# A change to a kernel

A Trainium2 kernel in raw Bass. Each change is traced through the code before it is run; then its result is given, and at the end why.

## The inputs

From the reference program:

~~~python
kernel_name = 'mk_gps_d1_gnn_r8_85d112'
~~~

The reference program's inputs, by name, type and shape:

~~~text
x: float32 [1250, 1024]
src: int32 [40000]
dst: int32 [40000]
L0_gnn_rms_w: float32 [1024]
L0_gnn_W_down: float32 [1024, 256]
L0_gnn_Wl: float32 [256, 256]
L0_gnn_Wr: float32 [256, 256]
L0_gnn_att: float32 [4, 64]
L0_gnn_W_up: float32 [256, 1024]
L0_mix_Wq: float32 [1024, 1024]
L0_mix_bq: float32 [1024]
L0_mix_Wk: float32 [1024, 1024]
L0_mix_bk: float32 [1024]
L0_mix_Wv: float32 [1024, 1024]
L0_mix_bv: float32 [1024]
L0_mix_Wo: float32 [1024, 1024]
L0_mix_bo: float32 [1024]
L0_ffn_gate_w: float32 [512, 1024]
L0_ffn_up_w: float32 [512, 1024]
L0_ffn_down_w: float32 [1024, 512]
L0_ffn_s_in: float32 [1]
L0_ffn_s_in_down: float32 [1]
~~~

## The kernel

This version passes the check below. Parts that the changes do not touch are left out, as marked.

~~~python
from contextlib import ExitStack
import concourse.bass as bass
from concourse import mybir
ALU = mybir.AluOpType
ACT = mybir.ActivationFunctionType
AX = mybir.AxisListType
F32 = mybir.dt.float32
I32 = mybir.dt.int32
BF16 = mybir.dt.bfloat16
F32R = mybir.dt.float32r
ds = bass.ds
N, D = 1250, 1024
E = 40000
HID, HEADS = 256, 4
DH = HID // HEADS
FF = 512
P = 128
KC = D // P
C = 125
NC = N // C
EC = E // C
TE = 128
NT = -(-E // TE)
ROWS = NT + 3
GP = 4
NPAIR = -(-(NT + NC - 1) // GP) * GP
NG = NPAIR // GP
# ... lines 28 to 34 stand in the diff
BIG = 1.0e30
PAD_DST = 4000.0
EXPM = 0x7F800000
SLOPE = 0.2
# ... lines 39 to 42 left out
class Steps:
    def __init__(self, eng, sem):
        self.eng, self.sem, self.base, self.n = eng, sem, 0, 0
    def mark(self, ins):
        self.n += 1
        ins.then_inc(self.sem, 1)
        return self.base + self.n
    def wait(self, value=None):
        self.eng.wait_ge(self.sem, self.base + self.n if value is None else value)
    def do(self, ins):
        self.mark(ins)
        self.wait()
def allocate(nc, ctx):
    k = Tensors()
    def sb(name, shape, dt=F32):
        return ctx.enter_context(nc.sbuf_tensor(name, shape, dt))
    k.src_list = nc.dram_tensor("src_list", (ROWS, TE), I32, kind="Internal").ap()
    k.dst_list = nc.dram_tensor("dst_list", (ROWS, TE), I32, kind="Internal").ap()
# ... lines 61 to 68 stand in the diff
    k.xr_parts = parts[0:C, :].bitcast(F32R).rearrange("p (c s w) -> p c s w", c=NC, s=2)
# ... lines 70 to 74 left out
    k.key_t = sb("key_t", [P, PB, TE])
    k.chunk_row = sb("chunk_row", [1, PB * P], I32)
    k.score = sb("score", [P, PB * P, HEADS])
    k.kv = sb("kv", [P, PANELS + 1, P])
    k.att_b = sb("att_b", [P, HID])
# ... lines 80 to 86 stand in the diff
    return k
def allocate_late(nc, ctx, k):
    def sb(name, shape, dt=F32):
        return ctx.enter_context(nc.sbuf_tensor(name, shape, dt))
# ... lines 91 to 94 left out
    k.gnn_t = sb("gnn_t", [P, 2, N])
def prepare(nc, a, k):
# ... lines 97 to 103 stand in the diff
        def ps(name, shape, dt=F32, ctx=ctx):
# ... lines 105 to 111 stand in the diff
        stats = S("stats", [C, NC, 2, 6])
        mean_var = S("mean_var", [C, NC, 2])
        sm = S("sm", [C, 8, NC])
        rstd = S("rstd", [C, NC])
        rn = S("rn", [C, NC])
        xd = S("xd", [C, 2, HID])
        xd_t = S("xd_t", [P, 2, 2, C])
# ... lines 119 to 125 stand in the diff
        o.dst_i = S("dst_i", [C, EC], I32)
# ... lines 127 to 136 stand in the diff
        o.pos_f = k.key_t[0:C, :, :].rearrange("p a b -> p (a b)")[:, 0:EC]
        o.count = k.parts[0:C, 0:N]
        o.base = k.parts[0:C, N:2 * N]
        o.first = k.parts[0:C, 2 * N:3 * N]
        o.hit = k.parts[0:C, 3 * N:4 * N]
        o.before = S("before", [C, C])
        o.one_c = S("one_c", [C, P])
        scratch = S("scratch", [C, EC])
# ... lines 145 to 148 left out
        chunk_125 = S("chunk_125", [P, PB])
# ... lines 150 to 154 left out
        rows_d = S("rows_d", [P, PB, TE], I32)
        rows_s = S("rows_s", [P, PB, TE], I32)
        rows_df = S("rows_df", [P, PB, TE])
        rows_sf = S("rows_sf", [P, PB, TE])
# ... lines 159 to 165 stand in the diff
        ps_lr = ps("ps_lr", [P, 512], ctx=ctx)
        ps_c = ps("ps_c", [P, 512], ctx=ctx)
        ps_down = ps_d, ps_c
# ... lines 169 to 182 left out
        s_w = sem("s_w", ctx)
        s_x = [sem(f"s_x{c}", ctx) for c in range(NC)]
        s_const = sem("s_const", ctx)
        s_list = sem("s_list", ctx)
# ... lines 187 to 191 left out
        s_sq = sem("s_sq", ctx)
        s_root = sem("s_root", ctx)
# ... lines 194 to 200 stand in the diff
        s_xdts = sem("s_xdts", ctx)
# ... lines 202 to 204 left out
        s_hi = sem("s_hi", ctx)
# ... lines 206 to 211 stand in the diff
        s_rows = sem("s_rows", ctx)
        s_local = sem("s_local", ctx)
# ... lines 214 to 216 left out
        with nc.Block() as block:
            @block.sync
            def _(sp):
                dst1 = a["dst"].rearrange("(a e) -> a e", a=1)
                sp.dma_start(o.dst_i[:, :], a["dst"].rearrange("(p t) -> p t", p=C)).then_inc(s_dsti, 16)
                sp.dma_start(o.next_i[0:C - 1, :], a["dst"][1:E - EC + 1].rearrange("(p t) -> p t", t=EC)).then_inc(s_dsti, 16)
                sp.dma_start(o.next_i[C - 1:C, 0:EC - 1], dst1[:, E - EC + 1:E]).then_inc(s_dsti, 16)
                sp.dma_start(o.next_i[C - 1:C, EC - 1:EC], dst1[:, E - 1:E]).then_inc(s_dsti, 16)
                sp.dma_start(o.src_i[:, :], a["src"].rearrange("(p t) -> p t", p=C)).then_inc(s_src, 16)
# ... lines 226 to 244 stand in the diff
                nc.gpsimd.memset(pad_i[:, 0, :], 0).then_inc(s_pad, 1)
                nc.gpsimd.memset(pad_i[:, 1, :], int(PAD_DST)).then_inc(s_pad, 1)
# ... lines 247 to 284 left out
            def _(v):
# ... lines 286 to 293 stand in the diff
                v.tensor_copy(o.unsorted[:, :], ps_c[:, 0:1]).then_inc(s_flag, 1)
                for c in range(NC - 1):
                    q.do(v.tensor_scalar(scratch[:, :], o.dst_f[:, :], float(C * (c + 1)), None, ALU.is_lt, ALU.add,
                                         accum_out=counts[:, c:c + 1]))
                v.wait_ge(s_flag, 1)
                with v.If(v.value_load(o.unsorted[0:1, 0:1]) > 0):
# ... lines 300 to 319 left out
                    with v.Fori(0, EC) as t:
# ... lines 321 to 324 left out
                        q.do(v.scalar_tensor_tensor(out=o.base, in0=o.node_row, scalar=o.dst_f[:, ds(t, 1)], in1=o.base,
                                                    op0=ALU.is_equal, op1=ALU.add))
                    v.tensor_copy(o.pos_i[:, :], o.pos_f).then_inc(s_pos, 1)
# ... lines 328 to 333 stand in the diff
                sp.dma_start(chunk_row[:, :], chunk_list.rearrange("(a b) p -> a (b p)", a=1)).then_inc(s_crow, 16)
                sp.wait_ge(s_local, 1)
                sp.dma_start(local_rows.rearrange("(b p) t -> p b t", b=PB), local_b[:, :, :]).then_inc(s_crow, 16)
# ... lines 337 to 345 left out
            def _(pool):
                g = Steps(pool, s_g)
                g.do(nc.gpsimd.memset(ident[:, :], 0.0))
                g.do(nc.gpsimd.affine_select(out=ident[:, :], in_=ident[:, :], compare_op=ALU.not_equal, fill=1.0,
                                             base=0, pattern=[[-1, P]], channel_multiplier=1))
# ... lines 351 to 366 left out
                for c in range(NC):
                    pool.wait_ge(s_hi, c + 1)
                    nc.gpsimd.tensor_tensor(xr_parts[:, c, 1, :], xr[:, c % 2, :], xr_parts[:, c, 0, :].bitcast(F32),
                                            ALU.subtract).then_inc(s_parts, 1)
            @block.tensor
            def _(pe):
                pe.wait_ge(s_const, 6)
                pe.matmul(ps_c[:, 0:NC - 1], ones[0:C, :], counts[:, :], start=True, stop=True).then_inc(s_cntp, 1)
# ... lines 375 to 395 stand in the diff
                    if c:
# ... lines 397 to 407 left out
                for i in range(NC + 3):
                    for lag, stage in enumerate((transposes, down, xd_transposes, left_right)):
# ... lines 410 to 435 stand in the diff
                def copy_xdt(c):
# ... lines 437 to 439 left out
                    act.activation(xd_t[:, c % 2, :, :], ps_s[:, 0:2 * C].rearrange("p (k n) -> p k n", k=2), ACT.Copy).then_inc(s_xdts, 1)
                def copy_lr(c):
# ... lines 442 to 445 left out
                    act.activation(xl_keep[:, c, 0:HID], ps_lr[0:C, 0:HID], ACT.Copy)
                    act.activation(xr[:, c % 2, :], ps_lr[0:C, HID:], ACT.Copy).then_inc(s_xlr, 1)
# ... lines 448 to 453 stand in the diff
            @block.vector
            def _(v):
# ... lines 456 to 466 left out
                q.do(v.tensor_scalar(tile_i[:, :], tile_of[:, :], float(ROWS - 1), None, ALU.min))
                v.sem_inc(s_tile, 1)
# ... lines 469 to 522 stand in the diff
                    q.do(v.tensor_tensor(zsum[:, :], xl, xr[:, c % 2, :], ALU.add))
                    q.mark(v.tensor_reduce(xl_keep[:, c, HID:XW], prod[:, :].rearrange("p (a b) -> p a b", b=DH), AX.X, ALU.add))
                    q.do(v.scalar_tensor_tensor(out=zsum[:, :], in0=zsum[:, :], scalar=-1.0, in1=zsum[:, :], op0=ALU.mult, op1=ALU.max))
                    v.sem_inc(s_rowx, 1)
# ... lines 527 to 532 stand in the diff
def weight_rows(a):
    return [a["L0_ffn_gate_w"].rearrange("o (b i) -> (o b) i", b=2),
            a["L0_ffn_up_w"].rearrange("o (b i) -> (o b) i", b=2),
# ... lines 536 to 542 stand in the diff
    wv_dram = a["L0_mix_Wv"].rearrange("(k p) o -> p k o", p=P)
    local_flat = local_rows.rearrange("(a r) t -> a (r t)", a=1)
    MS = 5
    BATCH = [(0, 4), (4, 4), (8, 2)]
    with ExitStack() as ctx:
        def sb(name, shape, dt=F32):
            return ctx.enter_context(nc.sbuf_tensor("score_" + name, shape, dt))
        def ps(name, shape):
            return ctx.enter_context(nc.psum_tensor("score_" + name, shape, F32))
        def sem(name):
            return ctx.enter_context(nc.semaphore("score_" + name))
        idx_now = sb("idx_now", [P, 2, SLOTS * GP], I32)
        gath = sb("gath", [P, SLOTS, GP, XW])
        zb = sb("zb", [P, 2, GP * HID])
# ... lines 557 to 571 stand in the diff
        s_gath = [sem(f"s_gath{i}") for i in range(SLOTS)]
# ... lines 573 to 575 left out
# ... lines 576 to 583 stand in the diff
        s_phi = sem("s_phi")
        s_vt = sem("s_vt")
        s_t = sem("s_t")
        s_tfree = sem("s_tfree")
        s_wt = sem("s_wt")
        s_wm = sem("s_wm")
# ... lines 590 to 593 left out
        with nc.Block() as block:
            @block.sync
            def _(sp):
                def local(g, s, j):
# ... lines 598 to 618 stand in the diff
                nc.gpsimd.memset(k_rows[:, :, :], 0.0).then_inc(s_init, 1)
                def indices(j, half):
# ... lines 621 to 644 left out
            def _(pe):
# ... lines 646 to 652 left out
                def target_rows(g, u, cs):
                    pe.wait_ge(s_mt, g + 3)
                    pe.wait_ge(s_z, g + 1)
                    for q in range(GP):
                        for part in range(2):
                            m = pe.matmul(ps_x[:, u, q // 2, (q % 2) * HID:(q % 2 + 1) * HID],
                                          mask_t[:, u, q * TE:(q + 1) * TE],
# ... lines 660 to 666 stand in the diff
                        use = first_use + tile
# ... lines 668 to 677 stand in the diff
                def rows_of(j, i, src, batch):
                    lo, count = BATCH[batch]
                    pe.wait_ge(s_tfree, 7 * j + i + 1)
                    for c in range(count):
                        t = pe.transpose(ps_t[0:C, c * P:(c + 1) * P], src[:, (lo + c) * C:(lo + c + 1) * C], ident[:, :])
                    t.then_inc(s_t, 1)
                def kv_product(j):
# ... lines 685 to 687 left out
                    m.then_inc(s_t, 1)
                pe.wait_ge(s_init, 2)
                with pe.Fori(0, NJ) as j:
# ... lines 691 to 714 stand in the diff
                    rows_of(NJ, i, v_t, i)
                kv_product(NJ)
            @block.scalar
            def _(act):
                act.sem_inc(s_mfree, 2)
                act.sem_inc(s_vt, 1)
                act.sem_inc(s_tfree, 1)
                act.wait_ge(s_init, 2)
# ... lines 723 to 735 stand in the diff
                def v_tile(j, tile):
                    lo, width = TILES[tile]
                    act.wait_ge(s_mix, 6 * j + 10 + tile)
                    act.nop().then_inc(s_tick, 1)
                    act.activation(v_t[:, lo:lo + width], ps_m[:, (3 + tile) % 2, 0:width], ACT.Identity,
                                   bias=bias_qkv[:, 2, ds(j, 1)]).then_inc(s_vt, 1)
                    act.wait_ge(s_vt, 3 * j + tile + 2)
                    act.sem_inc(s_mfree, 1)
                def rows_copy(j, i, dst, batch):
                    lo, count = BATCH[batch]
                    act.wait_ge(s_t, 7 * j + i + 2)
                    act.activation(dst[:, lo:lo + count, :], ps_t[0:C, 0:count * P].rearrange("p (c f) -> p c f", c=count),
                                   ACT.Copy).then_inc(s_tfree, 1)
                def kv_copy(j):
                    act.wait_ge(s_t, 7 * j + 5)
# ... lines 751 to 756 stand in the diff
                        if 1 <= s <= 3:
# ... lines 758 to 769 stand in the diff
                kv_copy(NJ)
            @block.vector
            def _(v):
                v.sem_inc(s_mt, 2)
                v.sem_inc(s_z, 2)
# ... lines 775 to 790 left out
                def reduce(g, s):
# ... lines 792 to 795 left out
                    v.tensor_tensor(k.score[:, ds(g * GP, GP), :], e16[:, :].rearrange("p (q h) -> p q h", q=GP),
                                    gath[:, s % SLOTS, :, HID:XW], ALU.add).then_inc(s_sc, 1)
# ... lines 798 to 807 stand in the diff
                with v.Fori(0, NJ) as j:
                    own.base, own.n = j * (2 * PERJ), 0
# ... lines 810 to 823 stand in the diff
                v.wait_ge(s_sc, NG + 5)
def maxima(nc, a, k):
    key = k.key_t
    with ExitStack() as ctx:
        def sb(name, shape, dt=F32):
            return ctx.enter_context(nc.sbuf_tensor("max_" + name, shape, dt))
        def ps(name, shape):
            return ctx.enter_context(nc.psum_tensor("max_" + name, shape, F32))
        def sem(name):
            return ctx.enter_context(nc.semaphore("max_" + name))
# ... lines 834 to 853 left out
        s_tr = sem("s_tr")
# ... lines 855 to 861 left out
        flat = lambda t: t.rearrange("p a b -> p (a b)")
        with nc.Block() as block:
# ... lines 864 to 869 stand in the diff
# ... lines 870 to 872 left out
                t.then_inc(s_tr, 1)
# ... lines 874 to 984 left out
        q.do(v.tensor_reduce(amax, blocks(x), AX.X, ALU.max, apply_absolute_value=True))
# ... lines 986 to 1009 left out
def aggregate(nc, a, k, s_late):
    w_rows = weight_rows(a)
    wq_dram = a["L0_mix_Wq"].rearrange("(k p) o -> p k o", p=P)
    xn_t, attn_t, ident = k.xn_t, k.big, k.ident
    sums_flat = k.sums.rearrange("p i w -> p (i w)")
    MS = 3
    Q_USE, A_USE, W_USE = (0, 1, 3), (2, 4, 6), (5, 7)
    with ExitStack() as ctx:
        def sb(name, shape, dt=F32):
            return ctx.enter_context(nc.sbuf_tensor("agg_" + name, shape, dt))
        def ps(name, shape):
            return ctx.enter_context(nc.psum_tensor("agg_" + name, shape, F32))
        def sem(name):
            return ctx.enter_context(nc.semaphore("agg_" + name))
        idx_now = sb("idx_now", [P, 2, SLOTS * GP], I32)
        gath = sb("gath", [P, SLOTS, GP, XW])
# ... lines 1026 to 1032 stand in the diff
        amax = sb("amax", [P, 32])
# ... lines 1034 to 1039 left out
        ps_m = ps("ps_m", [P, 2, 512])
# ... lines 1041 to 1049 left out
        s_mix = sem("s_mix")
        s_mfree = sem("s_mfree")
        s_qe = sem("s_qe")
        s_phi = sem("s_phi")
        s_kvn = sem("s_kvn")
        s_wt = sem("s_wt")
        s_xq = sem("s_xq")
        s_all = sem("s_all")
        s_wm = sem("s_wm")
# ... lines 1059 to 1147 left out
                def panel_slice(j, s):
                    cs = None
                    for m in range(MS * s, min(MS * s + MS, 3 * KC)):
                        tile, kk = m // KC, m % KC
                        lo, width = TILES[tile]
                        use = Q_USE[tile]
                        if m == 2 * KC:
                            attention(j, 0)
                        if kk == 0:
                            pe.wait_ge(s_mfree, 8 * j + use + 1)
                        mm = pe.matmul(ps_m[:, use % 2, 0:width], wq[:, kk, :], xn_t[:, kk, lo:lo + width],
                                       start=(kk == 0), stop=(kk == KC - 1))
                        if kk == KC - 1:
                            mm.then_inc(s_mix, 1)
                        if m == 0:
                            cs = chunks_of(j * PERJ)
                    return cs
# ... lines 1165 to 1335 left out
        def sb(name, shape, dt=F32):
            return ctx.enter_context(nc.sbuf_tensor("fin_" + name, shape, dt))
        def ps(name, shape, dt=F32):
            return ctx.enter_context(nc.psum_tensor("fin_" + name, shape, dt))
        def sem(name):
            return ctx.enter_context(nc.semaphore("fin_" + name))
# ... lines 1342 to 1357 left out
        stats = sb("stats", [C, 2, 6])
# ... lines 1359 to 1366 left out
        s_w = sem("s_w")
        s_x = [sem(f"s_xin{i}") for i in range(2)]
# ... lines 1369 to 1371 left out
        s_sq = sem("s_sq")
        s_root = sem("s_root")
# ... lines 1374 to 1383 left out
        s_t = sem("s_t")
# ... lines 1385 to 1579 left out
~~~

## The check

Each version is built for the chip and then run in the instruction-level simulator with its race detector on. The run must end, and the outputs must be finite and agree with the reference within bounds. A version can fail by a data race, a semaphore race, a deadlock, NaN or inf, wrong values, a read of memory that it has not written, or a refusal by the build. The simulator fills memory that was never written with NaN and refuses most reads of bytes that still belong to an earlier tile.

## Change 1, to the kernel above

~~~diff
--- before.py
+++ after.py
@@ -28,7 +28,7 @@
 PB = 3
 XW = HID + HEADS
 PANELS = D // P
-TILES = [(0, 417), (417, 417), (834, 416)]
+TILES = [(0, 418), (418, 416), (834, 416)]
 SLOTS = 5
 PERJ = 10
 NJ = (NG - 1) // PERJ
@@ -61,8 +61,12 @@
     k.xl_rows = nc.dram_tensor("xl_rows", (N, XW), F32, kind="Internal").ap()
     k.local_rows = nc.dram_tensor("local_rows", (PB * P, TE), BF16, kind="Internal").ap()
     k.chunk_list = nc.dram_tensor("chunk_list", (PB, P), I32, kind="Internal").ap()
+    base = -(-nc.sbuf_base // 32) * 32
+    assert 4 * KC * N % 32 == 0
     k.xn_t = sb("xn_t", [P, KC, N])
-    k.big = sb("big", [P, NC * D])
+    k.big = sb("big", [P, KC * N])
+    k.x_hi = nc.alloc_sbuf_tensor_at("x_hi", [P, KC, N], F32R, offset=base)
+    k.x_lo = nc.alloc_sbuf_tensor_at("x_lo", [P, KC, N], F32R, offset=base + 4 * KC * N)
     k.ident = sb("ident", [P, P])
     k.ident_b = sb("ident_b", [P, P], BF16)
     parts = k.parts = sb("parts", [P, NC * 2 * HID])
@@ -80,7 +84,6 @@
     k.w_max = sb("w_max", [P, NJ, 3])
     k.bias_qkv = sb("bias_qkv", [P, 3, KC])
     k.part_iota = sb("part_iota", [P, 1])
-    k.x_all = k.big[0:C, 0:NC * D].rearrange("p (c f) -> p c f", c=NC)
     k.wo = k.xn_t[:, :, 0:D]
     k.w_tile = k.score[:, :, :].rearrange("p (a i) h -> p a (i h)", a=3)
     k.work = parts[:, PB * P * EXTW:PB * P * EXTW + 3 * 512].rearrange("p (a i) -> p a i", a=3)
@@ -97,7 +100,7 @@
     xn_t, big, ident, ident_b, xr_parts, xl_keep = k.xn_t, k.big, k.ident, k.ident_b, k.xr_parts, k.xl_keep
     self_score, src_idx, dst_local, key_t, chunk_row, att_b = k.self_score, k.src_idx, k.dst_local, k.key_t, k.chunk_row, k.att_b
     kv, bias_qkv, part_iota, src_list, dst_list, xl_rows = k.kv, k.bias_qkv, k.part_iota, k.src_list, k.dst_list, k.xl_rows
-    local_rows, chunk_list, x_all = k.local_rows, k.chunk_list, k.x_all
+    local_rows, chunk_list, x_hi, x_lo = k.local_rows, k.chunk_list, k.x_hi, k.x_lo
     with ExitStack() as ctx:
         def S(name, shape, dt=F32):
             return ctx.enter_context(nc.sbuf_tensor(name, shape, dt))
@@ -105,7 +108,12 @@
             return ctx.enter_context(nc.psum_tensor(name, shape, dt))
         def sem(name, ctx=ctx):
             return ctx.enter_context(nc.semaphore(name))
+        XB = 5
+        x_rows = S("x_rows", [C, XB, D])
+        wd_at = -(-nc.sbuf_base // 32) * 32
         wd = S("wd", [P, KC, HID])
+        wd_lo = nc.alloc_sbuf_tensor_at("wd_lo", [P, KC, HID], F32R, offset=wd_at)
+        wd_hi = S("wd_hi", [P, KC, HID], F32R)
         wlr = S("wlr", [P, 2, 2 * HID])
         rms_col = S("rms_col", [P, KC])
         ones = S("ones", [P, P])
@@ -119,7 +127,6 @@
         xr = S("xr", [C, 2, HID])
         prod = S("prod", [C, HID])
         att06 = S("att06", [P, HID])
-        att_raw = S("att_raw", [P, HID])
         zsum = S("zsum", [C, HID])
         zred = S("zred", [C, HEADS])
         o = Tensors()
@@ -127,10 +134,9 @@
         o.src_i = S("src_i", [C, EC], I32)
         o.next_i = S("next_i", [C, EC], I32)
         o.dst_f = S("dst_f", [C, EC])
-        o.next_f = S("next_f", [C, EC])
         o.bad = S("bad", [C, 1])
         o.unsorted = S("unsorted", [P, 1], I32)
-        o.pos_i = S("pos_i", [C, EC], I32)
+        o.pos_i = o.next_i
         o.pos_now = S("pos_now", [C, 1], I32)
         o.val_now = S("val_now", [C, 2], I32)
         o.node_row = k.score[0:C, :, :].rearrange("p i h -> p (i h)")[:, 0:N]
@@ -159,7 +165,8 @@
         local_t = S("local_t", [P, PB, TE])
         local_b = S("local_b", [P, PB, TE], BF16)
         valid = S("valid", [P, PB, TE])
-        pad_i = S("pad_i", [1, 2, 512], I32)
+        PAD = 64
+        pad_i = S("pad_i", [1, 2, PAD], I32)
         ps_t = ps("ps_t", [P, 2, 2, 512], ctx=ctx)
         ps_d = ps("ps_d", [P, 512], ctx=ctx)
         ps_s = ps("ps_s", [P, 512], ctx=ctx)
@@ -194,7 +201,10 @@
         s_norm = sem("s_norm", ctx)
         s_tr = sem("s_tr", ctx)
         s_xt = sem("s_xt", ctx)
+        s_lo = sem("s_lo", ctx)
         s_wd = sem("s_wd", ctx)
+        s_wdh = sem("s_wdh", ctx)
+        s_wdl = sem("s_wdl", ctx)
         s_down = sem("s_down", ctx)
         s_xd = sem("s_xd", ctx)
         s_xdt = sem("s_xdt", ctx)
@@ -206,6 +216,7 @@
         s_parts = sem("s_parts", ctx)
         s_store = [sem(f"s_store{i}", ctx) for i in range(2)]
         s_rn = sem("s_rn", ctx)
+        s_att = sem("s_att", ctx)
         s_cnt = sem("s_cnt", ctx)
         s_cntp = sem("s_cntp", ctx)
         s_tile = sem("s_tile", ctx)
@@ -226,19 +237,20 @@
                 for lst, name in ((src_list, "src"), (dst_list, "dst")):
                     flat = lst.rearrange("r t -> (r t)")
                     sp.dma_start(flat[0:E].rearrange("(p t) -> p t", p=C), a[name].rearrange("(p t) -> p t", p=C)).then_inc(s_list, 16)
-                for c in range(NC):
-                    sp.dma_start(x_all[:, c, :], a["x"][C * c:C * c + C, :]).then_inc(s_x[c], 16)
+                for c in range(XB):
+                    sp.dma_start(x_rows[:, c, :], a["x"][C * c:C * c + C, :]).then_inc(s_x[c], 16)
                 sp.dma_start(wd[:, :, :], a["L0_gnn_W_down"].rearrange("(k p) n -> p k n", p=P)).then_inc(s_w, 16)
                 sp.dma_start(wlr[:, :, 0:HID], a["L0_gnn_Wl"].rearrange("(k p) n -> p k n", p=P)).then_inc(s_w, 16)
                 sp.dma_start(wlr[:, :, HID:], a["L0_gnn_Wr"].rearrange("(k p) n -> p k n", p=P)).then_inc(s_w, 16)
                 sp.dma_start(rms_col[:, :], a["L0_gnn_rms_w"].rearrange("(k p) -> p k", p=P), allow_slow_non_contiguous=True).then_inc(s_w, 16)
-                sp.dma_start(att_raw[:, :], a["L0_gnn_att"].rearrange("(a h) d -> a (h d)", a=1).to_broadcast([P, HID])).then_inc(s_w, 16)
+                sp.dma_start(att06[:, :], a["L0_gnn_att"].rearrange("(a h) d -> a (h d)", a=1).to_broadcast([P, HID])).then_inc(s_w, 16)
                 for i, name in enumerate(("L0_mix_bq", "L0_mix_bk", "L0_mix_bv")):
                     sp.dma_start(bias_qkv[:, i, :], a[name].rearrange("(k p) -> p k", p=P), allow_slow_non_contiguous=True).then_inc(s_w, 16)
                 sp.wait_ge(s_pad, 2)
                 for i, lst in enumerate((src_list, dst_list)):
                     flat = lst.rearrange("(a r) t -> a (r t)", a=1)
-                    sp.dma_start(flat[:, E:ROWS * TE], pad_i[:, i, 0:ROWS * TE - E]).then_inc(s_list, 16)
+                    sp.dma_start(flat[:, E:ROWS * TE].rearrange("a (n w) -> a n w", w=PAD),
+                                 pad_i[:, i:i + 1, :].to_broadcast([1, (ROWS * TE - E) // PAD, PAD])).then_inc(s_list, 16)
             @block.gpsimd
             def _(pool):
                 g = Steps(pool, s_now)
@@ -286,8 +298,8 @@
                 q = Steps(v, s_ov)
                 v.wait_ge(s_dsti, 64)
                 q.mark(v.tensor_copy(o.dst_f[:, :], o.dst_i[:, :]))
-                q.do(v.tensor_copy(o.next_f[:, :], o.next_i[:, :]))
-                q.do(v.tensor_tensor(scratch[:, :], o.next_f[:, :], o.dst_f[:, :], ALU.is_lt))
+                q.do(v.tensor_copy(scratch[:, :], o.next_i[:, :]))
+                q.do(v.tensor_tensor(scratch[:, :], scratch[:, :], o.dst_f[:, :], ALU.is_lt))
                 v.tensor_reduce(o.bad[:, :], scratch[:, :], AX.X, ALU.add).then_inc(s_bad, 1)
                 v.wait_ge(s_sum, 1)
                 v.wait_ge(s_bad, 1)
@@ -328,6 +340,9 @@
         with nc.Block() as block:
             @block.sync
             def _(sp):
+                for c in range(XB, NC):
+                    sp.wait_ge(s_tr, c - XB + 1)
+                    sp.dma_start(x_rows[:, c % XB, :], a["x"][C * c:C * c + C, :]).then_inc(s_x[c], 16)
                 sp.wait_ge(s_tile, 2)
                 sp.dma_start(chunk_list.rearrange("b p -> p b"), chunk_i[:, :], allow_slow_non_contiguous=True).then_inc(s_crow, 16)
                 sp.wait_ge(s_crow, 16)
@@ -375,21 +390,26 @@
                 def transposes(c):
                     pe.wait_ge(s_norm, c + 1)
                     if c >= 2:
-                        pe.wait_ge(s_xt, c - 1)
+                        pe.wait_ge(s_lo, c - 1)
                     for kk in range(KC):
                         t = pe.transpose(ps_t[:, c % 2, kk // 4, (kk % 4) * C:(kk % 4) * C + C],
-                                         x_all[:, c, kk * P:(kk + 1) * P], ident[0:C, 0:C])
+                                         x_rows[:, c % XB, kk * P:(kk + 1) * P], ident[0:C, 0:C])
                     t.then_inc(s_tr, 1)
                 def down(c):
-                    pe.wait_ge(s_xt, c + 1)
+                    pe.wait_ge(s_lo, c + 1)
                     if c == 0:
                         pe.wait_ge(s_wd, KC)
+                        pe.wait_ge(s_wdh, 1)
+                        pe.wait_ge(s_wdl, 1)
                         pe.wait_ge(s_w, 16 * 8)
                     if c >= 2:
                         pe.wait_ge(s_xd, c - 1)
                     for kk in range(KC):
-                        t = pe.matmul(ps_down[c % 2][0:C, 0:HID], xn_t[:, kk, C * c:C * c + C], wd[:, kk, :],
-                                      start=(kk == 0), stop=(kk == KC - 1))
+                        nodes = slice(C * c, C * c + C)
+                        pe.matmul(ps_down[c % 2][0:C, 0:HID], x_hi[:, kk, nodes], wd_hi[:, kk, :], start=(kk == 0), stop=False)
+                        pe.matmul(ps_down[c % 2][0:C, 0:HID], x_lo[:, kk, nodes], wd_hi[:, kk, :], start=False, stop=False)
+                        t = pe.matmul(ps_down[c % 2][0:C, 0:HID], x_hi[:, kk, nodes], wd_lo[:, kk, :],
+                                      start=False, stop=(kk == KC - 1))
                     t.then_inc(s_down, 1)
                 def xd_transposes(c):
                     pe.wait_ge(s_xd, c + 1)
@@ -410,26 +430,32 @@
                         if 0 <= i - lag < NC:
                             stage(i - lag)
                 pe.wait_ge(s_local, 2)
-                pe.wait_ge(s_xt, NC)
+                pe.wait_ge(s_lo, NC)
                 for i, t3 in enumerate((rows_sf, local_t)):
                     for b in range(PB):
                         t = pe.transpose(ps_t[:, i, 0, b * P:(b + 1) * P], t3[:, b, :], ident[:, :])
                 t.then_inc(s_lt, 1)
             @block.scalar
             def _(act):
-                for i in range(2):
-                    act.wait_ge(s_sq, i + 1)
-                    act.activation(sm[:, 2 * i + 1, :], sm[:, 2 * i, :], ACT.Sqrt).then_inc(s_root, 1)
+                def roots(half):
+                    cs = slice(half * XB, half * XB + XB)
+                    for i in range(2):
+                        act.wait_ge(s_sq, 2 * half + i + 1)
+                        act.activation(sm[:, 2 * i + 1, cs], sm[:, 2 * i, cs], ACT.Sqrt).then_inc(s_root, 1)
+                roots(0)
                 def copy_xt(c):
                     act.wait_ge(s_tr, c + 1)
                     for h in range(2):
-                        t = act.activation(xn_t[:, 4 * h:4 * h + 4, C * c:C * c + C],
+                        t = act.activation(x_hi[:, 4 * h:4 * h + 4, C * c:C * c + C],
                                            ps_t[:, c % 2, h, 0:4 * C].rearrange("p (k n) -> p k n", k=4), ACT.Copy)
                     t.then_inc(s_xt, 1)
+                    if c == 0:
+                        act.wait_ge(s_wd, KC)
+                        act.activation(wd_hi[:, :, :], wd[:, :, :], ACT.Copy).then_inc(s_wdh, 1)
                 def copy_xd(c):
                     act.wait_ge(s_down, c + 1)
-                    if c == 0:
-                        act.wait_ge(s_rn, 1)
+                    if c % XB == 0:
+                        act.wait_ge(s_rn, c // XB + 1)
                     if c >= 2:
                         act.wait_ge(s_xdt, c - 1)
                     act.activation(xd[:, c % 2, :], ps_down[c % 2][0:C, 0:HID], ACT.Copy, scale=rn[:, c:c + 1]).then_inc(s_xd, 1)
@@ -448,6 +474,8 @@
                     act.wait_ge(s_xlr, c + 1)
                     act.activation(xr_parts[:, c, 0, :], xr[:, c % 2, :], ACT.Copy).then_inc(s_hi, 1)
                 for i in range(NC + 3):
+                    if i == XB - 1:
+                        roots(1)
                     for lag, stage in enumerate((copy_xt, copy_xd, copy_xdt, copy_lr)):
                         if 0 <= i - lag < NC:
                             stage(i - lag)
@@ -469,54 +497,44 @@
                 q.do(v.tensor_copy(chunk_i[:, :], chunk_of[:, :]))
                 v.sem_inc(s_tile, 1)
                 q.do(v.tensor_scalar(chunk_125[:, :], chunk_of[:, :], float(C), None, ALU.mult))
-                for c in range(NC):
-                    v.wait_ge(s_x[c], 16)
+                def statistics(half):
+                    cs = slice(half * XB, half * XB + XB)
+                    def inv_root(i, dst):
+                        v.sem_inc(s_sq, 1)
+                        v.wait_ge(s_root, 2 * half + i + 1)
+                        q.do(v.reciprocal(sm[:, 4, cs], sm[:, 2 * i + 1, cs]))
+                        q.do(v.tensor_tensor(sm[:, 5, cs], sm[:, 4, cs], sm[:, 4, cs], ALU.mult))
+                        q.do(v.tensor_tensor(sm[:, 6, cs], sm[:, 5, cs], sm[:, 2 * i, cs], ALU.mult))
+                        q.do(v.tensor_scalar(sm[:, 7, cs], sm[:, 6, cs], -0.5, 1.5, ALU.mult, ALU.add))
+                        q.do(v.tensor_tensor(dst, sm[:, 4, cs], sm[:, 7, cs], ALU.mult))
+                    for c in range(half * XB, half * XB + XB):
+                        v.wait_ge(s_x[c], 16)
+                        for h in range(2):
+                            q.mark(v.bn_stats(stats[:, c, h, :], x_rows[:, c % XB, h * 512:(h + 1) * 512]))
+                    q.wait()
+                    for c in range(half * XB, half * XB + XB):
+                        q.mark(v.bn_aggr(mean_var[:, c, :], stats[:, c, :, :].rearrange("p a b -> p (a b)")))
+                    q.wait()
+                    q.do(v.tensor_scalar(sm[:, 0, cs], mean_var[:, cs, 1], 1e-5, None, ALU.add))
+                    inv_root(0, rstd[:, cs])
+                    q.do(v.tensor_tensor(sm[:, 5, cs], rstd[:, cs], rstd[:, cs], ALU.mult))
+                    q.do(v.tensor_tensor(sm[:, 6, cs], sm[:, 5, cs], mean_var[:, cs, 1], ALU.mult))
+                    q.do(v.tensor_scalar(sm[:, 2, cs], sm[:, 6, cs], 1e-6, None, ALU.add))
+                    for c in range(half * XB, half * XB + 2):
+                        normalise(c)
+                    inv_root(1, rn[:, cs])
+                    v.sem_inc(s_rn, 1)
+                def normalise(c):
+                    v.tensor_scalar(x_rows[:, c % XB, :], x_rows[:, c % XB, :], mean_var[:, c, 0:1], rstd[:, c:c + 1],
+                                    ALU.subtract, ALU.mult).then_inc(s_norm, 1)
+                def low_part(c):
+                    v.wait_ge(s_xt, c + 1)
                     for h in range(2):
-                        q.mark(v.bn_stats(stats[:, c, h, :], x_all[:, c, h * 512:(h + 1) * 512]))
-                q.wait()
-                for c in range(NC):
-                    q.mark(v.bn_aggr(mean_var[:, c, :], stats[:, c, :, :].rearrange("p a b -> p (a b)")))
-                q.wait()
-                def inv_root(i, dst):
-                    v.sem_inc(s_sq, 1)
-                    v.wait_ge(s_root, i + 1)
-                    q.do(v.reciprocal(sm[:, 4, :], sm[:, 2 * i + 1, :]))
-                    q.do(v.tensor_tensor(sm[:, 5, :], sm[:, 4, :], sm[:, 4, :], ALU.mult))
-                    q.do(v.tensor_tensor(sm[:, 6, :], sm[:, 5, :], sm[:, 2 * i, :], ALU.mult))
-                    q.do(v.tensor_scalar(sm[:, 7, :], sm[:, 6, :], -0.5, 1.5, ALU.mult, ALU.add))
-                    q.do(v.tensor_tensor(dst, sm[:, 4, :], sm[:, 7, :], ALU.mult))
-                q.do(v.tensor_scalar(sm[:, 0, :], mean_var[:, :, 1], 1e-5, None, ALU.add))
-                inv_root(0, rstd[:, :])
-                q.do(v.tensor_tensor(sm[:, 5, :], rstd[:, :], rstd[:, :], ALU.mult))
-                q.do(v.tensor_tensor(sm[:, 6, :], sm[:, 5, :], mean_var[:, :, 1], ALU.mult))
-                q.do(v.tensor_scalar(sm[:, 2, :], sm[:, 6, :], 1e-6, None, ALU.add))
-                for c in range(2):
-                    v.tensor_scalar(x_all[:, c, :], x_all[:, c, :], mean_var[:, c, 0:1], rstd[:, c:c + 1],
-                                    ALU.subtract, ALU.mult).then_inc(s_norm, 1)
-                v.wait_ge(s_w, 16 * 8)
-                v.tensor_scalar(att_b[:, :], att_raw[:, :], (1.0 - SLOPE) / 2, None, ALU.mult)
-                q.do(v.tensor_scalar(att06[:, :], att_raw[:, :], (1.0 + SLOPE) / 2, None, ALU.mult))
-                for kk in range(KC):
-                    v.tensor_scalar(wd[:, kk, :], wd[:, kk, :], rms_col[:, kk:kk + 1], None, ALU.mult).then_inc(s_wd, 1)
-                inv_root(1, rn[:, :])
-                v.sem_inc(s_rn, 1)
-                for c in range(2, NC):
-                    v.tensor_scalar(x_all[:, c, :], x_all[:, c, :], mean_var[:, c, 0:1], rstd[:, c:c + 1],
-                                    ALU.subtract, ALU.mult).then_inc(s_norm, 1)
-                v.wait_ge(s_rows, 16 * 6)
-                q.mark(v.tensor_copy(rows_sf[:, :, :], rows_s[:, :, :]))
-                q.do(v.tensor_copy(rows_df[:, :, :], rows_d[:, :, :]))
-                for b in range(PB):
-                    q.mark(v.tensor_scalar(local_t[:, b, :], rows_df[:, b, :], chunk_125[:, b:b + 1], None, ALU.subtract))
-                q.wait()
-                q.do(v.tensor_copy(local_b[:, :, :], local_t[:, :, :]))
-                v.sem_inc(s_local, 2)
-                q.do(v.tensor_scalar(valid[:, :, :], local_t[:, :, :], 0.0, None, ALU.is_ge))
-                q.do(v.scalar_tensor_tensor(out=valid[:, :, :], in0=local_t[:, :, :], scalar=float(C), in1=valid[:, :, :],
-                                            op0=ALU.is_lt, op1=ALU.mult))
-                q.do(v.scalar_tensor_tensor(out=key_t[:, :, :], in0=rows_df[:, :, :], scalar=1.0, in1=valid[:, :, :],
-                                            op0=ALU.add, op1=ALU.mult))
-                for c in range(NC):
+                        part = slice(4 * h, 4 * h + 4), slice(C * c, C * c + C)
+                        t = v.tensor_tensor(x_lo[:, part[0], part[1]], ps_t[:, c % 2, h, 0:4 * C].rearrange("p (k n) -> p k n", k=4),
+                                            x_hi[:, part[0], part[1]].bitcast(F32), ALU.subtract)
+                    t.then_inc(s_lo, 1)
+                def tables(c):
                     xl = xl_keep[:, c, 0:HID]
                     v.wait_ge(s_xlr, c + 1)
                     q.mark(v.tensor_tensor(prod[:, :], xl, att06[0:C, :], ALU.mult))
@@ -527,6 +545,47 @@
                     q.do(v.tensor_tensor(zsum[:, :], zsum[:, :], att_b[0:C, :], ALU.mult))
                     q.do(v.tensor_reduce(zred[:, :], zsum[:, :].rearrange("p (a b) -> p a b", b=DH), AX.X, ALU.add))
                     q.do(v.tensor_tensor(self_score[:, c, :], zred[:, :], xl_keep[:, c, HID:XW], ALU.add))
+                def pair_lists():
+                    v.wait_ge(s_rows, 16 * 6)
+                    q.mark(v.tensor_copy(rows_sf[:, :, :], rows_s[:, :, :]))
+                    q.do(v.tensor_copy(rows_df[:, :, :], rows_d[:, :, :]))
+                    for b in range(PB):
+                        q.mark(v.tensor_scalar(local_t[:, b, :], rows_df[:, b, :], chunk_125[:, b:b + 1], None, ALU.subtract))
+                    q.wait()
+                    q.do(v.tensor_copy(local_b[:, :, :], local_t[:, :, :]))
+                    v.sem_inc(s_local, 2)
+                    q.do(v.tensor_scalar(valid[:, :, :], local_t[:, :, :], 0.0, None, ALU.is_ge))
+                    q.do(v.scalar_tensor_tensor(out=valid[:, :, :], in0=local_t[:, :, :], scalar=float(C), in1=valid[:, :, :],
+                                                op0=ALU.is_lt, op1=ALU.mult))
+                    q.do(v.scalar_tensor_tensor(out=key_t[:, :, :], in0=rows_df[:, :, :], scalar=1.0, in1=valid[:, :, :],
+                                                op0=ALU.add, op1=ALU.mult))
+                statistics(0)
+                v.wait_ge(s_w, 16 * 8)
+                v.tensor_scalar(att_b[:, :], att06[:, :], (1.0 - SLOPE) / 2, None, ALU.mult).then_inc(s_att, 1)
+                v.wait_ge(s_att, 1)
+                q.do(v.tensor_scalar(att06[:, :], att06[:, :], (1.0 + SLOPE) / 2, None, ALU.mult))
+                for kk in range(KC):
+                    v.tensor_scalar(wd[:, kk, :], wd[:, kk, :], rms_col[:, kk:kk + 1], None, ALU.mult).then_inc(s_wd, 1)
+                for c in range(2, XB):
+                    normalise(c)
+                low_part(0)
+                v.wait_ge(s_wdh, 1)
+                v.tensor_tensor(wd_lo[:, :, :], wd[:, :, :], wd_hi[:, :, :].bitcast(F32), ALU.subtract).then_inc(s_wdl, 1)
+                low_part(1)
+                low_part(2)
+                low_part(3)
+                statistics(1)
+                low_part(4)
+                tables(0)
+                tables(1)
+                for c in range(XB, NC + 3):
+                    if c + 2 < NC:
+                        normalise(c + 2)
+                    if c < NC:
+                        low_part(c)
+                    tables(c - 3)
+                    if c == XB:
+                        pair_lists()
                 v.wait_ge(s_lt, 1)
                 q.mark(v.tensor_copy(src_idx[:, :], ps_t[:, 0, 0, 0:PB * P]))
                 q.do(v.tensor_copy(dst_local[:, :], ps_t[:, 1, 0, 0:PB * P]))
@@ -536,7 +595,7 @@
             a["L0_ffn_down_w"]]
 def score(nc, a, k):
     chunk_row, xr_parts, src_idx, xl_rows, local_rows = k.chunk_row, k.xr_parts, k.src_idx, k.xl_rows, k.local_rows
-    xn_t, kv, bias_qkv, att_b, ident = k.xn_t, k.kv, k.bias_qkv, k.att_b, k.ident
+    x_hi, x_lo, kv, bias_qkv, att_b, ident = k.x_hi, k.x_lo, k.kv, k.bias_qkv, k.att_b, k.ident
     xr_flat = xr_parts.rearrange("p c s w -> p (c s w)")
     w_rows = weight_rows(a)
     wk_dram = a["L0_mix_Wk"].rearrange("(k p) o -> p k o", p=P)
@@ -557,15 +616,15 @@
         e16 = sb("e16", [P, GP * HEADS])
         local_bc = sb("local_bc", [C, 2, GP * TE], BF16)
         mask_t = sb("mask_t", [C, 2, GP * TE], F32R)
-        wk = sb("wk", [P, KC, P])
-        wv = sb("wv", [P, KC, P])
-        k_exp = sb("k_exp", [P, 417])
-        k_relu = sb("k_relu", [P, 417])
+        w_raw = sb("w_raw", [P, KC, P])
+        w_hi = sb("w_hi", [P, KC, P], F32R)
+        w_lo = sb("w_lo", [P, KC, P], F32R)
+        k_exp = sb("k_exp", [P, TILES[0][1]])
         k_t = sb("k_t", [P, N])
         v_t = sb("v_t", [P, N])
         k_rows = sb("k_rows", [C, NC, P])
         v_rows = sb("v_rows", [C, NC, P])
-        w_tile = sb("w_tile", [P, 3, 512])
+        w_tile = sb("w_tile", [P, 512])
         ps_x = ps("ps_x", [P, 2, 2, 512])
         ps_m = ps("ps_m", [P, 2, 512])
         ps_t = ps("ps_t", [P, 512])
@@ -576,8 +635,10 @@
         s_z = sem("s_z")
         s_abs = sem("s_abs")
         s_sc = sem("s_sc")
-        s_wk = sem("s_wk")
-        s_wv = sem("s_wv")
+        s_raw = sem("s_raw")
+        s_whi = sem("s_whi")
+        s_wlo = sem("s_wlo")
+        s_wfree = sem("s_wfree")
         s_mix = sem("s_mix")
         s_mfree = sem("s_mfree")
         s_ke = sem("s_ke")
@@ -598,21 +659,23 @@
                     sp.wait_ge(s_mt, g + 1)
                     sp.dma_start(local_bc[:, s % 2, :], local_flat[:, ds(g * (GP * TE), GP * TE)].to_broadcast([C, GP * TE])
                                  ).then_inc(s_loc[s % 2], 16)
+                sp.dma_start(w_raw[:, :, :], wk_dram[:, :, 0:P]).then_inc(s_raw, 16)
                 with sp.Fori(0, NJ) as j:
                     for s in range(PERJ):
                         local(j * PERJ + s, s, j)
                         if s == 0:
-                            sp.wait_ge(s_mix, 6 * j + 3)
-                            sp.dma_start(wk[:, :, :], wk_dram[:, :, ds(j * P, P)]).then_inc(s_wk, 16)
-                        if s == 3:
-                            sp.wait_ge(s_mix, 6 * j + 6)
-                            sp.dma_start(wv[:, :, :], wv_dram[:, :, ds(j * P, P)]).then_inc(s_wv, 16)
+                            sp.wait_ge(s_wlo, 4 * j + 2)
+                            sp.dma_start(w_raw[:, :, :], wv_dram[:, :, ds(j * P, P)]).then_inc(s_raw, 16)
                         if s == 5:
-                            sp.wait_ge(s_wm, j + 1)
-                            for i in range(3):
-                                sp.dma_start(w_tile[:, i, :], w_rows[i][ds(j * P, P), :]).then_inc(s_wt, 16)
+                            sp.wait_ge(s_wlo, 4 * j + 4)
+                            sp.dma_start(w_raw[:, :, :], wk_dram[:, :, ds((j + 1) % NJ * P, P)]).then_inc(s_raw, 16)
+                        if s in (1, 5, 8):
+                            i = (1, 5, 8).index(s)
+                            sp.wait_ge(s_wm, 3 * j + i + 1)
+                            sp.dma_start(w_tile[:, :], w_rows[i][ds(j * P, P), :]).then_inc(s_wt, 16)
                 for s in range(2):
                     local(NG - 1 + s, s, NJ)
+                sp.wait_ge(s_raw, 32 * NJ + 16)
             @block.gpsimd
             def _(pool):
                 nc.gpsimd.memset(v_t[:, :], 0.0).then_inc(s_init, 1)
@@ -660,7 +723,7 @@
                                           xr_flat[:, ds(cs[q] * (2 * HID) + part * HID, HID)],
                                           start=(part == 0), stop=(part == 1))
                     m.then_inc(s_xr, 1)
-                def panel_slice(j, w, s, first_use, g):
+                def panel_slice(j, panel, s, first_use, g):
                     cs = None
                     for m in range(MS * s, min(MS * s + MS, 3 * KC)):
                         tile, kk = m // KC, m % KC
@@ -668,10 +731,16 @@
                         lo, width = TILES[tile]
                         if kk == 0:
                             pe.wait_ge(s_mfree, 6 * j + use + 1)
-                        mm = pe.matmul(ps_m[:, use % 2, 0:width], w[:, kk, :], xn_t[:, kk, lo:lo + width],
-                                       start=(kk == 0), stop=(kk == KC - 1))
+                        if tile == 0 and kk % (KC // 2) == 0:
+                            pe.wait_ge(s_wlo, 2 * panel + kk // (KC // 2) + 1)
+                        acc, cols = ps_m[:, use % 2, 0:width], slice(lo, lo + width)
+                        pe.matmul(acc, w_hi[:, kk, :], x_hi[:, kk, cols], start=(kk == 0), stop=False)
+                        pe.matmul(acc, w_hi[:, kk, :], x_lo[:, kk, cols], start=False, stop=False)
+                        mm = pe.matmul(acc, w_lo[:, kk, :], x_hi[:, kk, cols], start=False, stop=(kk == KC - 1))
                         if kk == KC - 1:
                             mm.then_inc(s_mix, 1)
+                        if tile == 2 and kk == KC // 2 - 1:
+                            mm.then_inc(s_wfree, 1)
                         if cs is None:
                             cs = chunks_of(g)
                     return cs
@@ -691,24 +760,20 @@
                     cs = chunks_of(j * PERJ)
                     for s in range(PERJ):
                         target_rows(j * PERJ + s, s % 2, cs)
-                        if s == 0:
-                            pe.wait_ge(s_wk, 16 * j + 16)
                         if s == 1:
                             pe.wait_ge(s_vt, 3 * j + 1)
                         if 1 <= s <= 3:
                             rows_of(j, s - 1, v_t, s - 1)
                         if s == 4:
                             kv_product(j)
-                        if s == 5:
-                            pe.wait_ge(s_wv, 16 * j + 16)
-                        if s == 6:
+                        if s == 7:
                             pe.wait_ge(s_phi, 3 * j + 4)
-                        if 6 <= s <= 8:
-                            rows_of(j, s - 2, k_t, s - 6)
+                        if 7 <= s <= 9:
+                            rows_of(j, s - 3, k_t, s - 7)
                         if s < 5:
-                            cs = panel_slice(j, wk, s, 0, j * PERJ + s + 1)
+                            cs = panel_slice(j, 2 * j, s, 0, j * PERJ + s + 1)
                         else:
-                            cs = panel_slice(j, wv, s - 5, 3, j * PERJ + s + 1)
+                            cs = panel_slice(j, 2 * j + 1, s - 5, 3, j * PERJ + s + 1)
                 target_rows(NG - 1, 0, chunks_of(NG - 1))
                 pe.wait_ge(s_vt, 3 * NJ + 1)
                 for i in range(3):
@@ -723,13 +788,24 @@
                 def absolute(g, u):
                     act.wait_ge(s_z, g + 3)
                     act.activation(zb[:, u, :], zb[:, u, :], ACT.Abs).then_inc(s_abs, 1)
+                def high_half(j, n, half):
+                    kks = slice(half * (KC // 2), (half + 1) * (KC // 2))
+                    if n:
+                        act.wait_ge(s_raw, 32 * j + 16 * (n + 1))
+                        if half == 0:
+                            act.wait_ge(s_wfree, 2 * j + n)
+                        else:
+                            act.wait_ge(s_mix, 6 * j + 6 + 3 * n)
+                    act.activation(w_hi[:, kks, :], w_raw[:, kks, :], ACT.Copy).then_inc(s_whi, 1)
                 def k_tile(j, tile):
-                    width = TILES[tile][1]
+                    lo, width = TILES[tile]
                     act.wait_ge(s_mix, 6 * j + 7 + tile)
                     act.wait_ge(s_phi, 3 * j + tile + 1)
+                    if tile == 0:
+                        act.wait_ge(s_t, 7 * j + 1)
                     act.nop().then_inc(s_tick, 1)
                     act.activation(k_exp[:, 0:width], ps_m[:, tile % 2, 0:width], ACT.Exp, bias=bias_qkv[:, 1, ds(j, 1)])
-                    act.activation(k_relu[:, 0:width], ps_m[:, tile % 2, 0:width], ACT.Relu,
+                    act.activation(k_t[:, lo:lo + width], ps_m[:, tile % 2, 0:width], ACT.Relu,
                                    bias=bias_qkv[:, 1, ds(j, 1)]).then_inc(s_ke, 1)
                     act.wait_ge(s_ke, 3 * j + tile + 1)
                     act.sem_inc(s_mfree, 1)
@@ -751,6 +827,9 @@
                     act.nop().then_inc(s_tick, 1)
                     act.activation(kv[0:64, ds(j, 1), 0:64], ps_t[0:64, 0:64].unsqueeze(1), ACT.Copy)
                     act.activation(kv[64:P, ds(j, 1), 64:P], ps_t[64:P, 64:P].unsqueeze(1), ACT.Copy).then_inc(s_tfree, 1)
+                act.wait_ge(s_raw, 16)
+                for half in range(2):
+                    high_half(0, 0, half)
                 with act.Fori(0, NJ) as j:
                     for s in range(PERJ):
                         absolute(j * PERJ + s, s % 2)
@@ -758,12 +837,16 @@
                             rows_copy(j, s - 1, v_rows, s - 1)
                         if s == 4:
                             kv_copy(j)
-                        if 6 <= s <= 8:
-                            rows_copy(j, s - 2, k_rows, s - 6)
+                        if 7 <= s <= 9:
+                            rows_copy(j, s - 3, k_rows, s - 7)
+                        if s in (4, 9):
+                            high_half(j, 1 + s // 9, 1)
                         if s in (1, 3, 4):
                             k_tile(j, (1, 3, 4).index(s))
                         if s in (6, 8, 9):
                             v_tile(j, (6, 8, 9).index(s))
+                        if s in (3, 8):
+                            high_half(j, 1 + s // 8, 0)
                 absolute(NG - 1, 0)
                 for i in range(3):
                     rows_copy(NJ, i, v_rows, i)
@@ -798,10 +881,14 @@
                 def phi(j, tile):
                     lo, width = TILES[tile]
                     v.wait_ge(s_ke, 3 * j + tile + 1)
-                    if tile == 0:
-                        v.wait_ge(s_t, 7 * j + 1)
                     v.scalar_tensor_tensor(out=k_t[:, lo:lo + width], in0=k_exp[:, 0:width], scalar=1.0,
-                                           in1=k_relu[:, 0:width], op0=ALU.min, op1=ALU.add).then_inc(s_phi, 1)
+                                           in1=k_t[:, lo:lo + width], op0=ALU.min, op1=ALU.add).then_inc(s_phi, 1)
+                def low_half(j, n, half):
+                    kks = slice(half * (KC // 2), (half + 1) * (KC // 2))
+                    v.wait_ge(s_whi, 4 * j + 2 * n + half + 1)
+                    v.tensor_tensor(w_lo[:, kks, :], w_raw[:, kks, :], w_hi[:, kks, :].bitcast(F32), ALU.subtract).then_inc(s_wlo, 1)
+                for half in range(2):
+                    low_half(0, 0, half)
                 mask(0, 0, 0)
                 mask(1, 1, 0)
                 add(0, 0, 0)
@@ -810,14 +897,19 @@
                     for s in range(PERJ):
                         g = j * PERJ + s
                         add(g + 1, s + 1, j)
+                        if s in (4, 9):
+                            low_half(j, 1 + s // 9, 1)
                         mask(g + 2, s + 2, j)
                         if s in (2, 4, 5):
                             phi(j, (2, 4, 5).index(s))
-                        if s == 8:
-                            v.wait_ge(s_wt, 48 * j + 48)
-                            v.tensor_reduce(k.w_max[:, ds(j, 1), :].rearrange("p a b -> p (a b)"), w_tile[:, :, :], AX.X, ALU.max,
+                        if s in (3, 6, 9):
+                            i = (3, 6, 9).index(s)
+                            v.wait_ge(s_wt, 48 * j + 16 * (i + 1))
+                            v.tensor_reduce(k.w_max[:, ds(j, 1), i], w_tile[:, :], AX.X, ALU.max,
                                             apply_absolute_value=True).then_inc(s_wm, 1)
                         reduce(g, s)
+                        if s in (3, 8):
+                            low_half(j, 1 + s // 8, 0)
                     assert own.n == 2 * PERJ
                 own.base, own.n = NJ * 2 * PERJ, 0
                 reduce(NG - 1, 0)
@@ -864,6 +956,8 @@
             @block.gpsimd
             def _(pool):
                 nc.gpsimd.memset(k.score[:, NPAIR:, :], 0.0).then_inc(s_pad, 1)
+                for kk in range(KC):
+                    nc.gpsimd.tensor_tensor(k.xn_t[:, kk, :], k.x_hi[:, kk, :].bitcast(F32), k.x_lo[:, kk, :].bitcast(F32), ALU.add)
             @block.tensor
             def _(pe):
                 pe.wait_ge(s_pad, 1)
@@ -1026,7 +1120,7 @@
         hot = sb("hot", [P, SLOTS, GP, C])
         node_iota = sb("node_iota", [P, C])
         wq = sb("wq", [P, KC, P])
-        q_exp = sb("q_exp", [P, 417])
+        q_exp = sb("q_exp", [P, TILES[0][1]])
         q_t = sb("q_t", [P, N])
         kv_now = sb("kv_now", [P, P])
         xq = sb("xq", [P, 3, 512], BF16)
~~~

### Trace

1. Hunks in order.
- Constants: `TILES` becomes 418/416/416.
- allocate: `big` shrinks to KC*N; `x_hi`/`x_lo` (F32R) are placed at fixed offsets over `xn_t`/`big`; `x_all` goes.
- prepare buffers: `x_rows` (5 slots), `wd_hi`, `wd_lo` over `wd`; `att_raw`, `next_f` go; `pos_i` aliases `next_i`; `pad_i` becomes 64 wide.
- prepare semaphores: `s_lo`, `s_wdh`, `s_wdl`, `s_att`.
- SP: five x loads in block 1, five in block 2 behind `s_tr`; broadcast pad DMA.
- PE: transposes/down use `s_lo`, three F32R matmuls per kk.
- ACT: `roots(half)`, `x_hi`, `wd_hi`.
- DVE: `statistics(half)`, `normalise`, `low_part`, `tables`, `pair_lists` reordered.
- score: `w_raw/w_hi/w_lo` replace `wk/wv`; one-slot `w_tile`; `k_relu` folded into `k_t`; k rows move to s=7..9.
- maxima: Pool rebuilds `xn_t`. aggregate: `q_exp` width.

2. Overlays. KC*N*4 = 40000 bytes, divisible by 32, so `xn_t` at `base` ends exactly where `big` begins, and `x_lo` at base+40000 covers it. `wd_at` is taken just before `wd`, after `x_rows` (20480 bytes). Addresses agree provided allocation aligns to 32, which the rounding expressions presume. `TILES` sums to 1250 and each width is under the 512-column bank.

3. Space. Score changes by +4096 (three 4096 buffers for two), -4096 (`w_tile`), about -1664 (`k_relu`, `k_exp`): smaller. Prepare gains 28672 and loses 1024+1280+1280+3584, with 960 from `big`. Many allocations are left out, so no total can be formed.

4. First-block edits. `scratch` receives `next_i` by `q.do`, then the compare runs in place; `q.do` waits for the marked `dst_f` as well. `pos_i` is written only in the unsorted branch, after `next_i` was read on the same engine and awaited. Padding: NT=313, ROWS*TE-E = 448 = 7*64, and both 64-wide rows are fully memset before `s_pad` 2. The repeat is in a DMA source, which the Trainium skill's DMA page allows. Closed.

5. Does slot reuse of `x_rows` race? DMA of chunk 5 waits `s_tr >= 1`; transposes(0) waited on `s_norm >= 1`, and normalise(0) followed the awaited bn_stats. Chunk 9 waits `s_tr >= 5`. Every earlier access to its slot precedes that. Closed.

6. Does `statistics(1)` deadlock? It needs `s_x[9]`, hence transposes(4), which needs `s_norm >= 5` (normalise 2..4 are issued earlier) and `s_lo >= 3` (low_part(2), earlier). PE reaches i=4 after i=3: down(2), xd_transposes(1), left_right(0); these use ACT copy_xd(0), copy_xd(1), copy_xdt(0), all in trips i <= 2. `s_rn` 1 comes from `statistics(0)`. ACT reaches `roots(1)` at i=4 before copy_xt(4), needing `s_sq` 3 then 4; DVE raises these inside `statistics(1)` and waits `s_root` 3, 4. low_part(4), needing copy_xt(4), follows. No cycle.

7. Later trips. DVE c=5: normalise(7), low_part(5), tables(2), pair_lists; tables cover 0..9, low_part 0..9, normalise 0..9. tables(2) needs copy_lr(2) in ACT i=5; its copy_xd(4) needs low_part(4), done. `pair_lists` waits `s_rows`; SP reaches the chunk DMAs after `s_tr` 5. copy_xd(5) waits `s_rn` 2. The waits inside copy_lr are left out; a wait on tables(c-2) would be met, since tables(0) precedes c=5.

8. PSUM banks. `ps_t[:, c%2, h]` is read by ACT, then by DVE after `s_xt`. transposes(c) waits `s_lo >= c-1`, which is low_part(c-2), the last reader of the same two banks. The last transposes wait `s_lo` NC. The PSUM page demands separation by bank × quadrant; each pair is ordered. low_part has one PSUM input, which that page permits.

9. `wd`. DVE scales eight kk (`s_wd` 8), ACT copies to `wd_hi` (`s_wdh`), then DVE writes `wd_lo` over `wd` after `s_wdh`. down waits for `s_wdl`. The DVE wait for low_part(0) needs copy_xt(0), which ACT issues before its `s_wd` wait. `att06`: `att_b` is computed and `s_att` awaited before the in-place scaling. Eight DMAs still feed `s_w`. Closed.

10. Are the F32R operands legal? All are written as F32R by ACT or DVE; moving widths 256, 418, 416 are even. The stationary in down has 125 columns at offsets C*c. The Trainium skill does not state an evenness rule for the stationary side, so this stays a small risk. Accumulation runs start on the first, stop on the last, one group per bank. hi·hi + lo·hi + hi·lo drops only lo·lo, so values stay close to fp32.

11. Weight pipeline in score. `s_raw`: 16 before the loop, wv(j) brings 32j+32, wk(j+1) 32j+48; `high_half` waits exactly these. `s_whi` and `s_wlo` reach 2 first, then 4j+3..4j+6. SP waits 4j+2 and 4j+4, so `w_raw` is consumed by both readers. PE panel 2j waits 4j+1, 4j+2; panel 2j+1 waits 4j+3, 4j+4.

12. Overwrite of `w_hi`/`w_lo`. m=19 (tile 2, kk=3) falls in slice 3 and raises `s_wfree`; m=23 falls in slice 4 and raises `s_mix`. ACT waits `s_wfree` 2j+n for half 0, and `s_mix` 6j+9 or 6j+12 for half 1. k_tile's 6j+7+tile gives the same base of 6. DVE writes `w_lo` only after `s_whi`. Ordered.

13. Could the loops deadlock at s=4 or s=9? DVE s=4: add(g+1) needs PE target_rows at s=5, which precedes the `s_wlo` wait there. Then low_half needs ACT's half 1, which needs PE's s=4 panel, finished. mask(g+2) needs SP local(6), behind SP's s=5 wait 4j+4; low_half comes before mask. ACT's high_half precedes k_tile(j,2), which needs phi(1) after that mask. At s=9, mask needs SP local at s=1 of j+1, behind 4j+6; low_half again precedes it. Closed.

14. `w_tile`. SP waits `s_wm` 3j+1, 3j+2, 3j+3 at s=1, 5, 8; DVE reduces at s=3, 6, 9 on 48j+16, +32, +48. The old first wait of 1 implies a starting increment. SP's s=8 wait follows local(8), so DVE s=6, whose mask needs local(8), proceeds. No cycle.

15. `k_t`. ACT Relu writes it after `s_t` 7j+1, the last k transpose of the previous trip (seven per trip, base 1). phi is in place after `s_ke`; PE reads at s=7 after `s_phi` 3j+4. Row indices i=4..6 keep the same `s_t`/`s_tfree` values. `s_phi` also protects `k_exp`. Closed.

16. `ds((j + 1) % NJ * P, P)` takes a remainder of a loop value, NJ = 8. At j=7 it yields panel 0, in bounds, and the spare load is awaited by `s_raw` 32*NJ+16. Whether the expression lowers is not printed.

17. maxima. Pool adds `x_hi` and `x_lo` into `xn_t` kk by kk, in place and elementwise, within each core's own partitions. The operands are SBUF, 4-byte. The consumer of `xn_t` is aggregate's panel, after this block. Other uses of `big` are left out.

18. Weighing. No certain fault was met. The riskiest new access is `w_lo`/`w_hi` being overwritten while PE still runs the panel; it is closed by `mm.then_inc(s_wfree, 1)` with `act.wait_ge(s_wfree, 2 * j + n)`. Residual risks are build rules for F32R and unseen space. The forecast is a pass.

Verdict before the run: it passes the check (chance of passing: 76 in 100).

### Result

The version passed the check.

## Why change 1 passed

A near version deadlocked:

~~~text
DeadlockException: Deadlock detected!
simulate(): machine quiescent with 5 timeline(s) still parked — deadlock:
  Core 0: DVE waits for SP, SP waits for DVE.
  The program has branches, so an instruction said to be still to come may never run.
  Core 0: DVE is stuck at I-3188 (EventSemaphore, just before kernel.py:865): score_s_loc1 (Sem167) is 32 and must be >= 48. SP I-1386 (DMACopy, kernel.py:660) adds 16 on each pass of its loop, and SP is stuck in that loop at I-1424; 5 more instructions would add to it.
[cut]
~~~

From that version to this one:

~~~diff
--- before.py
+++ after.py
@@ -670,6 +670,6 @@
                             sp.wait_ge(s_wlo, 4 * j + 4)
                             sp.dma_start(w_raw[:, :, :], wk_dram[:, :, ds((j + 1) % NJ * P, P)]).then_inc(s_raw, 16)
-                        if s in (1, 4, 7):
-                            i = (1, 4, 7).index(s)
+                        if s in (1, 5, 8):
+                            i = (1, 5, 8).index(s)
                             sp.wait_ge(s_wm, 3 * j + i + 1)
                             sp.dma_start(w_tile[:, :], w_rows[i][ds(j * P, P), :]).then_inc(s_wt, 16)
~~~

The near version broke at the refill of the single-slot `w_tile` in `score`. SP refills it behind `sp.wait_ge(s_wm, 3 * j + i + 1)`, and DVE raises `s_wm` at s = 3, 6, 9, after that trip's `mask(g + 2, s + 2, j)`. That mask needs `local` for s + 2, which SP issues in its own trip s + 2. The SP wait must therefore come after that `local`.

In the near version `s in (1, 4, 7)` put the second wait at s = 4. In the first loop trip it needs DVE's reduction at s = 3, which follows the mask for row 5; `local(5)` comes only in SP's trip 5. The message fits: `score_s_loc1` is 32, from rows 1 and 3, and 48 needs row 5; DVE waits for SP and SP for DVE. The 7 has the same fault, with row 8 (not run: the stop at 4 comes first).

`if s in (1, 5, 8):` lets `local(5)` and `local(8)` go first. For s = 1, the reduction at s = 9 of the trip before needs row 11, which is `local` at s = 1 itself, issued before the wait. The rule, from the code: a queue stands at its wait, so nothing behind it may be needed to meet that wait.

On a chip. No chip run of this version is shown, and a pass in the simulator leaves that open.

The trace in hindsight. The forecast was right. Step 14 decided it, "SP's s=8 wait follows local(8)", and its values 3j+1 to 3j+3 and 48j+16 to 48j+48 recount. It wrote out only the s = 8 refill; the s = 5 refill, which stood at s = 4 in the near version and stopped it there, rests on `local(5)` preceding the wait, and s = 1 on row 11. Both hold, but its "No cycle" did not show them.

The pass settles the doubts of step 3 (space), step 10 (125 stationary columns in F32R) and step 16 (the remainder inside `ds`), for the build and simulator only. Step 7 rested on left-out lines in `copy_lr`, step 17 on left-out uses of `big`, and step 2 on an assumed 32-byte alignment.

To carry over. When a buffer refilled inside a software-pipelined loop loses slots, check each refill wait separately: the consumer iteration that frees the slot may first need a later load from the same issuing queue, and that load must stand before the wait.
